# A change to a kernel

A Trainium2 kernel in raw Bass. Each change is traced through the code before it is run; then its result is given, and at the end why.

## The inputs

The reference program's inputs, by name, type and shape:

~~~text
dense_ctx: float32 [2048, 16]
ids: int32 [2048, 24]
tbl_0: float32 [125000, 16]
tbl_1: float32 [125000, 16]
tbl_2: float32 [125000, 16]
tbl_3: float32 [1250, 16]
tbl_4: float32 [12500, 16]
tbl_5: float32 [1250, 16]
tbl_6: float32 [12500, 16]
tbl_7: float32 [125000, 16]
tbl_8: float32 [125000, 16]
tbl_9: float32 [1000, 16]
tbl_10: float32 [125000, 16]
tbl_11: float32 [1250, 16]
tbl_12: float32 [12500, 16]
tbl_13: float32 [125000, 16]
tbl_14: float32 [125000, 16]
tbl_15: float32 [125000, 16]
tbl_16: float32 [125000, 16]
tbl_17: float32 [12500, 16]
tbl_18: float32 [12500, 16]
tbl_19: float32 [1000, 16]
tbl_20: float32 [125000, 16]
tbl_21: float32 [12500, 16]
tbl_22: float32 [125000, 16]
tbl_23: float32 [1000, 16]
W_top1: float32 [208, 512]
b_top1: float32 [512]
W_top2: float32 [512, 256]
b_top2: float32 [256]
W_top3: float32 [256, 1]
L0_rec_W0: float32 [576, 64]
L0_rec_W1: float32 [1536, 64]
L0_rec_W2: float32 [1536, 64]
~~~

## The kernel

This version passes the check below.

~~~python
from contextlib import ExitStack
import concourse.bass as bass
from concourse import mybir
F32 = mybir.dt.float32
BF16 = mybir.dt.bfloat16
I32 = mybir.dt.int32
U32 = mybir.dt.uint32
ALU = mybir.AluOpType
ACT = mybir.ActivationFunctionType
AX = mybir.AxisListType
B, F, D, H, DENSE = 2048, 24, 16, 64, 16
T1, T2 = 512, 256
TB = 128
TILES = B // TB
PAIRS = 2 * TILES
PB = TB // 2
COLS = PB * D
BLK = COLS // 2
BB = BLK // D
CH = COLS // 128
CB = 128 // D
PARTS = 3
KX = PARTS * F
SH = F // 2 + 1
SHC = 5
L0_ROWS = [SHC * F, SHC * F, 2 * F + F // 2]
FC = F // 2
GF = FC + 1
FC_STEPS = FC // 2
WIDE = [(1, 3, 5), (0, 1, 3, 5)]
WIDE_AT = sorted({*WIDE[0], *WIDE[1]})
GP = 4
def spread_schedule():
    a = [("two", 0, i) for i in range(FC_STEPS)]
    b = [("two", 1, i) for i in range(FC_STEPS)]
    s = [("one", i) for i in range(3)]
    full = [a[0], a[1], s[0], a[2], a[3], s[1], a[4], a[5], s[2]] + b
    return full, s, a + b
FULL, FIRST, LAST = spread_schedule()
PER_SLOT = len(FULL)
SPREADS = PER_SLOT - len(WIDE[0] + WIDE[1])
NZ = 5
PICKS = [FC * 128, 3 * SHC * F, F, 128]
class Slot:
    def __init__(self, q, r, number=None):
        self.q, self.r = q, r
        n = number
        self.one = n is None or n < PAIRS
        self.two = n is None or 1 <= n <= PAIRS
        self.gram = n is None or 2 <= n
        self.steps = FULL if self.one and self.two else FIRST if self.one else LAST if self.two else []
        self.split = n != 0 and (r % 2 == 0 or n == 1) and (n is None or n <= PAIRS - 4)
        self.turn = r % 2 == 1 and (n is None or n <= PAIRS - 3)
        self.group_ends = self.gram and (r - 2) % GP == GP - 1
        self.number = n
        self.done = 0 if n == 0 else q * PER_SLOT - (PER_SLOT - 3)
        self.spreads_done = 0 if n == 0 else q * SPREADS - (SPREADS - 3)
        self.spread_at = [p for p, step in enumerate(self.steps) if step[0] == "one" or step[2] not in WIDE[step[1]]]
    def nth(self, pos):
        return self.done + (pos + 1)
    def nth_of(self, *step):
        return self.nth(self.steps.index(step))
    def nth_spread(self, pos):
        return self.spreads_done + (self.spread_at.index(pos) + 1)
    def place(self, pos):
        return (self.spread_at.index(pos) + (self.number != 0)) % 2
    def buffer(self, pos):
        return (pos + (3 if self.number != 0 else 0)) % NZ
assert PER_SLOT % NZ == 0 and SPREADS % 2 == 0
def tower(nc, x):
    with ExitStack() as ctx:
        def sb(name, shape, dt=F32):
            return ctx.enter_context(nc.sbuf_tensor(name, shape, dt))
        def sem(name):
            return ctx.enter_context(nc.semaphore(name))
        w0a = sb("w0a", [SHC * F, 3, H])
        w0b = sb("w0b", [SHC * F, 3, H])
        w1 = sb("w1", [128, FC, H])
        w2 = sb("w2", [128, FC, H])
        wt1a = sb("wt1a", [2 * H, T1])
        wt1b = sb("wt1b", [H + DENSE, T1])
        wt2 = sb("wt2", [128, T1 // 128, T2])
        wt3 = sb("wt3", [128, T2 // 128])
        bt1 = sb("bt1", [128, T1 // 128])
        bt2 = sb("bt2", [128, T2 // 128])
        picks = sb("picks", [128, sum(PICKS)], BF16)
        at = [sum(PICKS[:n]) for n in range(len(PICKS) + 1)]
        spread_two = picks[0:KX, at[0]:at[1]].rearrange("k (c m) -> k c m", c=FC)
        spread_one = picks[0:KX, at[1]:at[2]].rearrange("k (c m) -> k c m", c=3)
        collect = picks[0:KX, at[2]:at[3]]
        ident = picks[:, at[3]:at[4]]
        fold = sb("fold", [128, H])
        own_row = sb("own_row", [128, CB])
        idx = sb("idx", [128, 2, F], I32)
        emb = sb("emb", [TB, 2, F, D])
        rest = sb("rest", [TB, F, D])
        parts = sb("parts", [TB, D, PARTS, F], BF16)
        x0s = sb("x0s", [KX, 2, TB * D], BF16)
        rep = sb("rep", [SHC * F, 2, COLS])
        prod = sb("prod", [128, NZ, 2, BLK])
        x1 = sb("x1", [128, 2, COLS])
        x2 = sb("x2", [128, COLS])
        x2t = sb("x2t", [128, CH, H])
        x0t = sb("x0t", [128, 2, CH, F])
        diag = sb("diag", [128, 2, CH, CB, 1 + F])
        sum1 = sb("sum1", [128, PAIRS * BB])
        gram = sb("gram", [128, GF, GP * PB])
        wide = sb("wide", [128, 2, len(WIDE_AT), 2, COLS])
        z12 = sb("z12", [2 * H, B])
        z0d = sb("z0d", [H + DENSE, B])
        h1 = [x1[:].rearrange("p a c -> p (a c)"),
              diag[:].rearrange("p a c b f -> p (a c b f)")[:, 0:4 * 512]]
        h2 = [x2[:, :], sb("h2b", [128, 1024])[:, :]] + [prod[:, n].rearrange("p b c -> p (b c)") for n in range(2)]
        y = sb("y", [128, 512])
        ps = [ctx.enter_context(nc.psum_tensor(f"spread{i}", [128, 2, BLK], F32)) for i in range(2)]
        acc1 = ctx.enter_context(nc.psum_tensor("acc1", [128, BLK], F32))
        acc2 = ctx.enter_context(nc.psum_tensor("acc2", [128, BLK], F32))
        misc = [ctx.enter_context(nc.psum_tensor(f"misc{i}", [128, BLK], F32)) for i in range(2)]
        weights_in = sem("weights_in")
        ids_in = [sem(f"ids_in{i}") for i in range(2)]
        gathered = [sem(f"gathered{i}") for i in range(2)]
        stored = sem("stored")
        w0_zeroed, w0_summed = sem("w0_zeroed"), sem("w0_summed")
        diag_ones, picks_done = sem("diag_ones"), sem("picks_done")
        hi_done, rest_done, mid_done, lo_done = sem("hi_done"), sem("rest_done"), sem("mid_done"), sem("lo_done")
        turned, turn_copied = sem("turned"), sem("turn_copied")
        rep_in = [sem(f"rep_in{i}") for i in range(2)]
        spread = sem("spread")
        multiplied = sem("multiplied")
        contracted = sem("contracted")
        acc1_summed, x1_copied, x2_copied = sem("acc1_summed"), sem("x1_copied"), sem("x2_copied")
        x0t_ready, x0t_copied = sem("x0t_ready"), sem("x0t_copied")
        diag_done = sem("diag_done")
        x2t_ready, x2t_copied = sem("x2t_ready"), sem("x2t_copied")
        gram_ready, gram_copied = sem("gram_ready"), sem("gram_copied")
        out2_ready, z12_copied, z0_copied = sem("out2_ready"), sem("z12_copied"), sem("z0_copied")
        x0_stored = sem("x0_stored")
        wide_in = [sem(f"wide_in{i}") for i in range(2)]
        mm1_ready, h1_done = sem("mm1_ready"), sem("h1_done")
        mm2_ready, h2_done = sem("mm2_ready"), sem("h2_done")
        mm3_ready, y_done = sem("mm3_ready"), sem("y_done")
        picks_f32 = prod[:].rearrange("p a b c -> p (a b c)")[:, 0:sum(PICKS)]
        loads = [
            (picks_f32, x["picks"]), (fold[:, :], x["fold"]), (own_row[:, :], x["own_row"]),
        ]
        w0s = x["w0_lower"].shape[0]
        loads += [(w0a[0:SHC * F, c, :], x["w0_upper"][c * SHC * F:(c + 1) * SHC * F, :]) for c in range(2)]
        loads += [(w0a[0:L0_ROWS[2], 2, :], x["w0_upper"][2 * SHC * F:w0s + F, :])]
        loads += [(w0b[F:SHC * F, 0, :], x["w0_lower"][0:(SHC - 1) * F, :]),
                  (w0b[0:SHC * F, 1, :], x["w0_lower"][(SHC - 1) * F:(2 * SHC - 1) * F, :]),
                  (w0b[0:L0_ROWS[2], 2, :], x["w0_lower"][(2 * SHC - 1) * F:w0s, :])]
        loads += [(w1[:, :, :], x["w1"].rearrange("(c p) o -> p c o", p=128))]
        loads += [(w2[:, :, :], x["w2"].rearrange("(c p) o -> p c o", p=128))]
        loads += [(wt1a[:, :], x["wt1"][H:3 * H, :]), (wt1b[0:H, :], x["wt1"][0:H, :]),
                  (wt1b[H:H + DENSE, :], x["wt1"][3 * H:3 * H + DENSE, :]),
                  (z0d[H:H + DENSE, :], x["dense_t"]), (wt2[:, :, :], x["wt2"].rearrange("(c p) n -> p c n", p=128)),
                  (wt3[:, :], x["wt3"]), (bt1[:, :], x["bt1"]), (bt2[:, :], x["bt2"])]
        ALL_LOADED = 16 * len(loads)
        def gathers_of(tile):
            return 16 * F * (tile // 2 + 1)
        def wide_loads(p):
            return 16 * 2 * len(WIDE_AT) * (p // 2 + 1)
        def rep_loads(p):
            return 16 * SHC * (p // 2 + 1)
        block = ctx.enter_context(nc.Block())
        @block.sync
        def _(sp):
            def fetch_ids(s, tile, before):
                sp.wait_ge(gathered[s], before)
                sp.dma_start(idx[:, s, :], x["ids"][bass.ds(tile * TB, TB), :]).then_inc(ids_in[s], 16)
            def store_x0(s, tile, gathered_value):
                sp.wait_ge(gathered[s], gathered_value)
                sp.dma_start(x["x0_rows"].rearrange("f (b d) -> b f d", d=D)[bass.ds(tile * TB, TB)], emb[:, s])\
                  .then_inc(x0_stored, 16)
                sp.wait_ge(x0_stored, tile * 16 + 16)
            def load_rep(p, parity):
                for k in range(SHC):
                    sp.dma_start(rep[k * F:(k + 1) * F, parity, :], x["x0_rows"][:, bass.ds(p * COLS, COLS)])\
                      .then_inc(rep_in[parity], 16)
            def load_wide(p, parity):
                rows = x["x0_rows"].rearrange("(i k h) n -> h i k n", k=2, h=2)
                for n, i in enumerate(WIDE_AT):
                    blocks = [blk for blk in range(2) if i in WIDE[blk]]
                    first, cols = blocks[0] * BLK, len(blocks) * BLK
                    for half in range(2):
                        src = rows[half, i:i + 1, :, bass.ds(p * COLS + first, cols)].broadcast_to([H, 2, cols])
                        sp.dma_start(wide[H * half:H * half + H, parity, n, :, first:first + cols], src)\
                          .then_inc(wide_in[parity], 16)
            for t in range(2):
                sp.dma_start(idx[:, t, :], x["ids"][t * TB:(t + 1) * TB, :]).then_inc(ids_in[t], 16)
            for dst, src in loads:
                sp.dma_start(dst, src).then_inc(weights_in, 16)
            store_x0(0, 0, gathers_of(0))
            load_rep(0, 0)
            fetch_ids(0, 2, gathers_of(0))
            load_rep(1, 1)
            load_wide(0, 0)
            load_wide(1, 1)
            store_x0(1, 1, gathers_of(1))
            sp.wait_ge(multiplied, 3)
            load_rep(2, 0)
            fetch_ids(1, 3, gathers_of(1))
            def slot_loads(p, r, tile, gathered_value, ids, last):
                sp.wait_ge(multiplied, p * PER_SLOT - (PER_SLOT - 3))
                load_wide(p, r % 2)
                if tile is not None:
                    s = (r // 2 + 1) % 2
                    store_x0(s, tile, gathered_value)
                if not last:
                    load_rep(p + 1, (r + 1) % 2)
                if ids:
                    fetch_ids(s, tile + 2, gathered_value)
            with sp.Fori(0, (PAIRS - 8) // 4) as i:
                for j in range(4):
                    odd = j % 2 == 1
                    slot_loads(i * 4 + (2 + j), (2 + j) % 4, i * 2 + (3 + j) // 2 if odd else None,
                               i * (16 * F) + 16 * F * ((3 + j) // 4 + 1), odd, False)
            for p in range(PAIRS - 6, PAIRS):
                tile = (p + 1) // 2 if p % 2 and p < PAIRS - 1 else None
                slot_loads(p, p % 4, tile, gathers_of(tile) if tile else None, False, p == PAIRS - 1)
            sp.wait_ge(y_done, 1)
            sp.dma_start(x["out"].rearrange("(n b) a -> n (b a)", n=4), y[0:128:32, :]).then_inc(stored, 16)
            sp.wait_ge(stored, 16)
        @block.gpsimd
        def _(pool):
            def gather(s, first, last):
                for f in range(first, last):
                    nc.gpsimd.indirect_dma_start(
                        out=emb[:, s, f, :], out_offset=None, in_=x["tables"][f],
                        in_offset=bass.IndirectOffsetOnAxis(ap=idx[:, s, f:f + 1].bitcast(U32), axis=0),
                    ).then_inc(gathered[s], 16)
            def diagonals(slot):
                q, s = slot.q, (slot.r - 1) % 2
                pool.wait_ge(x0t_copied, q)
                if slot.gram:
                    pool.wait_ge(gram_ready, q * 2 - 3)
                nc.gpsimd.tensor_tensor(
                    diag[:, s, :, :, 1:1 + F], x0t[:, s, :, :].unsqueeze(2).broadcast_to([128, CH, CB, F]),
                    own_row[:, :].unsqueeze(1).unsqueeze(3).broadcast_to([128, CH, CB, F]), ALU.mult,
                ).then_inc(diag_done, 1)
            for s in range(2):
                pool.wait_ge(ids_in[s], 16)
                gather(s, 0, F)
            pool.wait_ge(weights_in, ALL_LOADED)
            for s in range(2):
                nc.gpsimd.tensor_copy(diag[:, s, :, :, 0],
                                      own_row[:, :].unsqueeze(1).broadcast_to([128, CH, CB])).then_inc(diag_ones, 1)
            def slot_work(slot, fetch):
                s, half = slot.r // 2, slot.r % 2
                if fetch and half == 0:
                    if slot.number is None:
                        ids_value, rest_value = fetch
                    else:
                        t = slot.q // 2
                        ids_value, rest_value = 16 * ((t + 2) // 2 + 1), t + 1
                    pool.wait_ge(ids_in[s], ids_value)
                    pool.wait_ge(rest_done, rest_value)
                    pool.wait_ge(x0_stored, rest_value * 16)
                if slot.two:
                    diagonals(slot)
                if fetch:
                    gather(s, half * F // 2, (half + 1) * F // 2)
            slot_work(Slot(0, 0, 0), True)
            slot_work(Slot(1, 1, 1), True)
            with pool.Fori(0, (PAIRS - 8) // 4) as i:
                for j in range(4):
                    t0 = 1 + j // 2
                    slot_work(Slot(i * 4 + (2 + j), (2 + j) % 4),
                              (i * 16 + 16 * ((t0 + 2) // 2 + 1), i * 2 + (t0 + 1)))
            for n in range(PAIRS - 6, PAIRS + 1):
                slot_work(Slot(n, n % 4, n), n < PAIRS - 4)
        @block.scalar
        def _(act):
            copy = ACT.Copy
            def split_hi(s, gathered_value, turned_value):
                act.wait_ge(gathered[s], gathered_value)
                if turned_value is not None:
                    act.wait_ge(turned, turned_value)
                nc.scalar.activation(parts[:, :, 0, :].rearrange("p d f -> p f d"), emb[:, s, :, :], copy)\
                    .then_inc(hi_done, 1)
            def split_mid(rest_value):
                act.wait_ge(rest_done, rest_value)
                nc.scalar.activation(parts[:, :, 1, :].rearrange("p d f -> p f d"), rest[:, :, :], copy)\
                    .then_inc(mid_done, 1)
            def copy_turned(s, g, value):
                act.wait_ge(turned, value)
                nc.scalar.activation(
                    x0s[:, s, :].rearrange("k (b d) -> k d b", d=D)[:, g * 8:g * 8 + 8, :],
                    misc[g][0:KX, :].bitcast(BF16).rearrange("k (d b) -> k d b", b=TB), copy,
                ).then_inc(turn_copied, 1)
            def copy_x1(slot):
                act.wait_ge(acc1_summed, slot.q + 1)
                for blk in range(2):
                    for half in range(2):
                        c = nc.scalar.activation(x1[H * half:H * half + H, slot.r % 2, blk * BLK:(blk + 1) * BLK],
                                                 acc1[H * blk:H * blk + H, :], copy)
                c.then_inc(x1_copied, 1)
            def copy_x2(slot, blk):
                act.wait_ge(contracted, slot.nth_of("two", blk, FC_STEPS - 1))
                nc.scalar.activation(x2[:, blk * BLK:(blk + 1) * BLK], acc2[:, :], copy).then_inc(x2_copied, 1)
            def copy_gram(slot, part):
                q = slot.q
                act.wait_ge(gram_ready, q * 2 + (part - 3))
                cols = CH // 2 * CB
                first = (slot.r - 2) % GP * PB + part * cols
                nc.scalar.activation(
                    gram[:, :, first:first + cols].rearrange("p f (c b) -> p c b f", b=CB),
                    misc[part][:, 0:cols * GF].rearrange("p (c b f) -> p c b f", b=CB, f=GF), copy,
                ).then_inc(gram_copied, 1)
            def copy_sum1():
                z0 = z0d[0:H, :].rearrange("p (q k b) -> p k q b", k=2, b=BB)
                for k in range(2):
                    last = nc.scalar.activation(z0[:, k], sum1[H * k:H * k + H, :].rearrange("p (q b) -> p q b", b=BB), copy)
                last.then_inc(z0_copied, 1)
            def hidden1(nb):
                for m in range(T1 // 128):
                    n = nb * (T1 // 128) + m
                    act.wait_ge(mm1_ready, n + 1)
                    if m == 0 and nb >= 2:
                        act.wait_ge(mm2_ready, 2 * (nb - 1))
                    nc.scalar.activation(h1[nb % 2][:, m * 512:(m + 1) * 512], ps[n % 2][:, 0, :], ACT.Relu,
                                         bias=bt1[:, m:m + 1]).then_inc(h1_done, 1)
            def copy_out2(g):
                act.wait_ge(out2_ready, g + 1)
                for k in range(2):
                    half = GP * PB // 2
                    nc.scalar.activation(z12[H:2 * H, bass.ds(g * (GP * PB) + k * half, half)],
                                         misc[0][H * k:H * k + H, 0:half], copy)
                nc.scalar.activation(z12[0:H, bass.ds(g * (GP * PB), GP * PB)], gram[0:H, 0, :], copy)\
                    .then_inc(z12_copied, 1)
            def slot_work(slot, gathered_value, group):
                q, r = slot.q, slot.r
                tile_s = (1 if slot.number == 1 else r // 2 + 1) % 2
                if slot.split:
                    T = 1 if slot.number == 1 else None
                    split_hi(tile_s, gathered_value, 2 if T else q + 2)
                if slot.two:
                    act.wait_ge(x0t_ready, q)
                    if slot.number != 1:
                        act.wait_ge(diag_done, q - 1)
                    nc.scalar.activation(x0t[:, (r - 1) % 2, :, :], misc[0][:, 0:CH * F].rearrange("p (c f) -> p c f", f=F),
                                         copy).then_inc(x0t_copied, 1)
                if slot.gram:
                    act.wait_ge(x2t_ready, q - 1)
                    nc.scalar.activation(x2t[:, :, :], misc[1][:, :].rearrange("p (c o) -> p c o", o=H), copy)\
                        .then_inc(x2t_copied, 1)
                    if not slot.two:
                        hidden1(0)
                    copy_gram(slot, 0)
                if slot.split:
                    split_mid(2 if slot.number == 1 else T_of(slot))
                if slot.gram:
                    copy_gram(slot, 1)
                if slot.turn:
                    copy_turned(((r + 1) // 2) % 2, 0, q + 2)
                    copy_turned(((r + 1) // 2) % 2, 1, q + 3)
                if slot.two:
                    copy_x2(slot, 0)
                if slot.one:
                    copy_x1(slot)
                if slot.gram and not slot.two:
                    hidden1(1)
                if slot.group_ends:
                    copy_out2(group)
                if slot.two:
                    copy_x2(slot, 1)
            def T_of(slot):
                return slot.half + 2 if slot.half is not None else slot.q // 2 + 2
            act.wait_ge(weights_in, ALL_LOADED)
            nc.scalar.activation(picks[:, :], picks_f32, copy).then_inc(picks_done, 1)
            split_hi(0, gathers_of(0), None)
            split_mid(1)
            copy_turned(0, 0, 1)
            copy_turned(0, 1, 2)
            for n in (0, 1):
                slot = Slot(n, n, n)
                slot.half = None
                slot_work(slot, gathers_of(1), None)
            with act.Fori(0, (PAIRS - 4) // 4) as i:
                for j in range(4):
                    slot = Slot(i * 4 + (2 + j), (2 + j) % 4)
                    slot.half = i * 2 + (1 + j // 2)
                    slot_work(slot, i * (16 * F) + 16 * F * ((2 + j // 2) // 2 + 1), i)
            for n in range(PAIRS - 2, PAIRS + 2):
                slot = Slot(n, n % 4, n)
                slot.half = None
                slot_work(slot, None, PAIRS // GP - 1)
                if n == PAIRS:
                    copy_sum1()
            hidden1(2)
            hidden1(3)
        @block.vector
        def _(dve):
            def split_rest(s, hi_value):
                dve.wait_ge(hi_done, hi_value)
                nc.vector.tensor_tensor(rest[:, :, :], emb[:, s, :, :], parts[:, :, 0, :].rearrange("p d f -> p f d"),
                                        ALU.subtract).then_inc(rest_done, 1)
            def split_lo(mid_value):
                dve.wait_ge(mid_done, mid_value)
                nc.vector.tensor_tensor(parts[:, :, 2, :].rearrange("p d f -> p f d"), rest[:, :, :],
                                        parts[:, :, 1, :].rearrange("p d f -> p f d"), ALU.subtract)\
                    .then_inc(lo_done, 1)
            def product(slot, pos, step):
                nth = slot.nth(pos)
                if slot.number is None or nth - NZ > 0:
                    dve.wait_ge(contracted, nth - NZ)
                through_psum = pos in slot.spread_at
                if through_psum:
                    dve.wait_ge(spread, slot.nth_spread(pos))
                    src = ps[slot.place(pos)]
                dst = prod[:, slot.buffer(pos)]
                if step[0] == "one":
                    if step[1] == 0:
                        dve.wait_ge(rep_in[slot.r % 2], slot.rep_value)
                    rows = L0_ROWS[step[1]]
                    nc.vector.tensor_tensor(dst[0:rows].rearrange("p a c -> p (a c)"), src[0:rows].rearrange("p a c -> p (a c)"),
                                            rep[0:rows, slot.r % 2, :], ALU.mult).then_inc(multiplied, 1)
                else:
                    _, blk, i = step
                    if i == 0 and blk == 0:
                        dve.wait_ge(x1_copied, slot.q)
                    if not through_psum:
                        if i == WIDE[0][0] and blk == 0:
                            dve.wait_ge(wide_in[(slot.r - 1) % 2], slot.wide_value)
                        src = wide[:, (slot.r - 1) % 2, WIDE_AT.index(i), :, blk * BLK:(blk + 1) * BLK]
                    xx = x1[:, (slot.r - 1) % 2, blk * BLK:(blk + 1) * BLK].unsqueeze(1).broadcast_to([128, 2, BLK])
                    nc.vector.tensor_tensor(dst, src[:, :, :], xx, ALU.mult).then_inc(multiplied, 1)
            def sum_x1(slot):
                dve.wait_ge(contracted, slot.nth_of("one", 2))
                nc.vector.tensor_reduce(sum1[:, bass.ds(slot.q * BB, BB)], acc1[:, :].rearrange("p (b d) -> p b d", d=D),
                                        AX.X, ALU.add).then_inc(acc1_summed, 1)
            def slot_work(slot):
                T = None
                for pos, step in enumerate(slot.steps):
                    product(slot, pos, step)
                    if slot.split and pos == 2:
                        split_rest(slot.split_s, slot.split_value)
                    if slot.split and pos == 6:
                        split_lo(slot.split_value)
                    if slot.one and pos == (10 if slot.steps is FULL else 2):
                        sum_x1(slot)
            nc.vector.memset(w0b[0:F, 0, :], 0.0).then_inc(w0_zeroed, 1)
            dve.wait_ge(weights_in, ALL_LOADED)
            dve.wait_ge(w0_zeroed, 1)
            nc.vector.tensor_tensor(w0a[:, 0:2, :], w0a[:, 0:2, :], w0b[:, 0:2, :], ALU.add).then_inc(w0_summed, 1)
            nc.vector.tensor_tensor(w0a[0:L0_ROWS[2], 2, :], w0a[0:L0_ROWS[2], 2, :], w0b[0:L0_ROWS[2], 2, :], ALU.add)\
                .then_inc(w0_summed, 1)
            split_rest(0, 1)
            split_lo(1)
            for n in (0, 1):
                slot = Slot(n, n, n)
                slot.split_s, slot.split_value, slot.wide_value = 1, 2, wide_loads(0)
                slot.rep_value = rep_loads(n)
                slot_work(slot)
            with dve.Fori(0, (PAIRS - 4) // 4) as i:
                for j in range(4):
                    slot = Slot(i * 4 + (2 + j), (2 + j) % 4)
                    slot.split_s = (j // 2) % 2
                    slot.split_value = i * 2 + (3 + j // 2)
                    slot.wide_value = i * (2 * wide_loads(0)) + wide_loads(1 + j)
                    slot.rep_value = i * (2 * rep_loads(0)) + rep_loads(2 + j)
                    slot_work(slot)
            for n in range(PAIRS - 2, PAIRS + 2):
                slot = Slot(n, n % 4, n)
                slot.wide_value, slot.rep_value = wide_loads(n - 1), rep_loads(n)
                slot_work(slot)
            for nb in range(4):
                for m in range(2):
                    dve.wait_ge(mm2_ready, 2 * nb + m + 1)
                    nc.vector.tensor_scalar(h2[nb][:, m * 512:(m + 1) * 512], ps[m][:, 1, :], bt2[:, m:m + 1], 0.0,
                                            ALU.add, ALU.max).then_inc(h2_done, 1)
            dve.wait_ge(mm3_ready, 1)
            nc.vector.tensor_copy(y[:, :], acc1[:, :]).then_inc(y_done, 1)
        @block.tensor
        def _(pe):
            def turn(s_group, value):
                g = s_group
                if g == 0:
                    pe.wait_ge(lo_done, value)
                dst = misc[g][0:KX, :].bitcast(BF16)
                for k in range(8):
                    m = nc.tensor.transpose(dst[:, k * TB:(k + 1) * TB],
                                            parts[:, g * 8 + k, :, :].rearrange("b p f -> b (p f)"), ident[:, :])
                m.then_inc(turned, 1)
            def spread_into(slot, pos):
                step = slot.steps[pos]
                dst = ps[slot.place(pos)]
                if step[0] == "two":
                    _, blk, i = step
                    r = (slot.r - 1) % 4
                    base = (r % 2) * COLS + blk * BLK
                    for k in range(2):
                        m = nc.tensor.matmul(dst[:, k, :], spread_two[:, 2 * i + k, :],
                                             x0s[:, r // 2, base:base + BLK], start=True, stop=True)
                    m.then_inc(spread, 1)
                    return
                c, rows = step[1], L0_ROWS[step[1]]
                if c == 0 and slot.r % 2 == 0:
                    pe.wait_ge(turn_copied, slot.q + 2)
                base = (slot.r % 2) * COLS
                for blk in range(2):
                    m = nc.tensor.matmul(dst[0:rows, blk, :], spread_one[:, c, 0:rows],
                                         x0s[:, slot.r // 2, base + blk * BLK:base + (blk + 1) * BLK], start=True, stop=True)
                m.then_inc(spread, 1)
            def contract(slot, pos):
                step, z = slot.steps[pos], prod[:, slot.buffer(pos)]
                if step[0] == "one":
                    c, rows = step[1], L0_ROWS[step[1]]
                    if c == 0 and (slot.number is None or slot.number > 0):
                        pe.wait_ge(x1_copied, slot.q)
                    for blk in range(2):
                        m = nc.tensor.matmul(acc1[H * blk:H * blk + H, :], w0a[0:rows, c, :], z[0:rows, blk, :],
                                             start=c == 0, stop=c == 2)
                    m.then_inc(contracted, 1)
                    return
                _, blk, i = step
                if i == 0 and (blk == 1 or slot.number != 1):
                    pe.wait_ge(x2_copied, slot.q * 2 + (blk - 2))
                for k in range(2):
                    m = nc.tensor.matmul(acc2[H * k:H * k + H, :], w1[:, 2 * i + k, :], z[:, k, :],
                                         start=i == 0, stop=i == FC_STEPS - 1)
                m.then_inc(contracted, 1)
            def gram_before(slot):
                return slot.number >= PAIRS if slot.number is not None and slot.r % 2 == 0 else slot.r % 2 == 1 and slot.number != 1
            def collect_x0t(slot):
                r = (slot.r - 1) % 4
                if gram_before(slot):
                    pe.wait_ge(gram_copied, slot.q * 2 - 5)
                for c in range(CH):
                    base = (r % 2) * COLS + c * 128
                    m = nc.tensor.matmul(misc[0][:, c * F:(c + 1) * F], x0s[:, r // 2, base:base + 128], collect[:, :],
                                         start=True, stop=True)
                m.then_inc(x0t_ready, 1)
            def turn_x2(slot, blk):
                q = slot.q
                pe.wait_ge(x2_copied, q * 2 + (blk - 3))
                if blk == 0 and gram_before(slot):
                    pe.wait_ge(gram_copied, q * 2 - 4)
                half = CH // 2
                for c in range(blk * half, (blk + 1) * half):
                    m = nc.tensor.matmul(misc[1][:, c * H:(c + 1) * H], x2[:, c * 128:(c + 1) * 128], fold[:, :],
                                         start=True, stop=True)
                if blk == 1:
                    m.then_inc(x2t_ready, 1)
            def gram_of(slot, part):
                q, s = slot.q, slot.r % 2
                if part == 0:
                    pe.wait_ge(x2t_copied, q - 1)
                    pe.wait_ge(diag_done, q - 1)
                    if slot.two:
                        pe.wait_ge(x0t_copied, q)
                    else:
                        pe.wait_ge(gram_copied, q * 2 - 5)
                width = CB * GF
                for c in range(CH // 2):
                    for odd in range(2):
                        ch = part * (CH // 2) + c
                        m = nc.tensor.matmul(misc[part][H * odd:H * odd + H, c * width:(c + 1) * width], x2t[:, ch, :],
                                             diag[:, s, ch, :, FC * odd:FC * odd + GF], start=True, stop=True)
                m.then_inc(gram_ready, 1)
            def sum_group(slot):
                pe.wait_ge(gram_copied, slot.q * 2 - 2)
                if slot.turn:
                    pe.wait_ge(turn_copied, slot.q + 2)
                half = GP * PB // 2
                for c in range(FC):
                    for k in range(2):
                        m = nc.tensor.matmul(misc[0][H * k:H * k + H, 0:half], w2[:, c, :],
                                             gram[:, 1 + c, k * half:(k + 1) * half], start=c == 0, stop=c == FC - 1)
                m.then_inc(out2_ready, 1)
            def layer1(nb):
                if nb == 0:
                    pe.wait_ge(z0_copied, 1)
                if nb == 3:
                    pe.wait_ge(z12_copied, PAIRS // GP)
                cols = slice(nb * 512, (nb + 1) * 512)
                for m_ in range(4):
                    n = nb * 4 + m_
                    if n >= 2:
                        pe.wait_ge(h1_done, n - 1)
                    nc.tensor.matmul(ps[n % 2][:, 0, :], wt1a[:, m_ * 128:(m_ + 1) * 128], z12[:, cols], start=True, stop=False)
                    nc.tensor.matmul(ps[n % 2][:, 0, :], wt1b[:, m_ * 128:(m_ + 1) * 128], z0d[:, cols], start=False, stop=True)\
                        .then_inc(mm1_ready, 1)
            def slot_work(slot, after, lo_value, group=None):
                q = slot.q
                count = len(slot.steps)
                for pos in range(max(count, 1)):
                    if slot.steps:
                        pe.wait_ge(multiplied, slot.nth(pos))
                        if pos in slot.spread_at:
                            ahead = slot.spread_at.index(pos) + 2
                            if ahead < len(slot.spread_at):
                                spread_into(slot, slot.spread_at[ahead])
                            elif after.steps:
                                spread_into(after, after.spread_at[ahead - len(slot.spread_at)])
                        contract(slot, pos)
                    if pos == 0 and slot.two:
                        collect_x0t(slot)
                    if pos == 0 and slot.gram:
                        turn_x2(slot, 0)
                    if slot.gram and pos == (1 if count else 0):
                        turn_x2(slot, 1)
                        if not count:
                            layer1(0)
                    if slot.gram and pos == (3 if count else 0):
                        gram_of(slot, 0)
                    if slot.gram and pos == (4 if count else 0):
                        gram_of(slot, 1)
                        if not count:
                            layer1(1)
                    if slot.turn and pos == (7 if slot.number == 1 else 6):
                        if slot.gram:
                            pe.wait_ge(gram_copied, q * 2 - 3)
                        else:
                            pe.wait_ge(x0t_copied, q)
                        turn(0, lo_value)
                    if slot.turn and pos == (8 if slot.number == 1 else 7):
                        if slot.gram:
                            pe.wait_ge(gram_copied, q * 2 - 2)
                        turn(1, None)
                    if slot.group_ends and pos == (11 if count else 0):
                        sum_group(slot)
                    if slot.group_ends and count and pos == count - 1:
                        pe.wait_ge(z12_copied, group + 1)
            pe.wait_ge(weights_in, ALL_LOADED)
            pe.wait_ge(picks_done, 1)
            turn(0, 1)
            turn(1, None)
            pe.wait_ge(turn_copied, 2)
            first, second = Slot(0, 0, 0), Slot(1, 1, 1)
            spread_into(first, 0)
            spread_into(first, 1)
            pe.wait_ge(w0_summed, 2)
            slot_work(first, second, None)
            slot_work(second, Slot(2, 2, 2), 2)
            with pe.Fori(0, (PAIRS - 4) // 4) as i:
                for j in range(4):
                    slot_work(Slot(i * 4 + (2 + j), (2 + j) % 4), Slot(i * 4 + (3 + j), (3 + j) % 4),
                              i * 2 + ((3 + j) // 2 + 1), i)
            for n in range(PAIRS - 2, PAIRS + 2):
                slot_work(Slot(n, n % 4, n), Slot(n + 1, (n + 1) % 4, n + 1), None, PAIRS // GP - 1)
            def layer2(nb):
                pe.wait_ge(h1_done, 4 * nb + 4)
                if nb > 0:
                    pe.wait_ge(h2_done, 2 * nb)
                for m_ in range(2):
                    for k in range(4):
                        m = nc.tensor.matmul(ps[m_][:, 1, :], wt2[:, k, m_ * 128:(m_ + 1) * 128],
                                             h1[nb % 2][:, k * 512:(k + 1) * 512], start=k == 0, stop=k == 3)
                    m.then_inc(mm2_ready, 1)
            for nb in range(4):
                layer2(nb)
                if nb + 2 < 4:
                    layer1(nb + 2)
            pe.wait_ge(h2_done, 8)
            for k in range(2):
                for nb in range(4):
                    m = nc.tensor.matmul(acc1[32 * nb:32 * nb + 32, :], wt3[:, k:k + 1].broadcast_to([128, 32]),
                                         h2[nb][:, k * 512:(k + 1) * 512], start=k == 0, stop=k == 1)
            m.then_inc(mm3_ready, 1)
def selections(np):
    row_f = np.arange(KX) % F
    two = row_f[:, None, None] == (2 * np.arange(FC)[:, None] + np.arange(128)[None, :] // H)[None]
    m = np.arange(SHC * F)
    fields = [(m % F + SHC * c + m // F) % F for c in range(3)]
    one = np.stack([row_f[:, None] == f[None, :] for f in fields], axis=1)
    order = list(range(0, F, 2)) + list(range(1, F, 2))
    picks = np.zeros((128, sum(PICKS)), np.float32)
    picks[0:KX, 0:-128] = np.concatenate(
        [two.reshape(KX, -1), one.reshape(KX, -1), row_f[:, None] == np.array(order)[None, :]], axis=1)
    picks[:, -128:] = np.eye(128)
    own_row = np.zeros((128, CB), np.float32)
    own_row[:] = np.arange(128)[:, None] // D == np.arange(CB)[None, :]
    return {"picks": picks, "fold": np.concatenate([np.eye(H, dtype=np.float32)] * (128 // H)), "own_row": own_row}
def unordered_pairs():
    upper, lower = [], []
    for k in range(SH):
        for f in range(F if k < SH - 1 else F // 2):
            g = (f + k) % F
            upper.append(f * F + g)
            if k:
                lower.append(g * F + f)
    return upper, lower
def kernel(**inputs):
    import numpy as np
    import concourse.bacc as bacc
    from concourse.bass_utils import run_bass_kernel_spmd
    upper, lower = unordered_pairs()
    w0 = np.asarray(inputs["L0_rec_W0"])
    arrays = {
        "dense_t": np.ascontiguousarray(np.asarray(inputs["dense_ctx"]).T), "ids": inputs["ids"],
        "w0_upper": np.ascontiguousarray(w0[upper]), "w0_lower": np.ascontiguousarray(w0[lower]),
        "w1": inputs["L0_rec_W1"], "w2": inputs["L0_rec_W2"], "wt1": inputs["W_top1"], "wt2": inputs["W_top2"],
        "wt3": inputs["W_top3"].reshape(-1, 128).T, "bt1": inputs["b_top1"].reshape(-1, 128).T,
        "bt2": inputs["b_top2"].reshape(-1, 128).T,
    } | {f"table{f}": inputs[f"tbl_{f}"] for f in range(F)}
    arrays = {n: np.ascontiguousarray(a) for n, a in arrays.items()} | selections(np)
    nc = bacc.Bacc("TRN2", target_bir_lowering=False, num_devices=1)
    aps = {n: nc.dram_tensor(f"in_{n}", a.shape, mybir.dt.from_np(a.dtype), kind="ExternalInput").ap()
           for n, a in arrays.items()}
    aps["tables"] = [aps.pop(f"table{f}") for f in range(F)]
    aps["x0_rows"] = nc.dram_tensor("x0_rows", (F, B * D), F32, kind="Internal").ap()
    aps["out"] = nc.dram_tensor("out", (B, 1), F32, kind="ExternalOutput").ap()
    tower(nc, aps)
    r = run_bass_kernel_spmd(nc, [{f"in_{n}": a for n, a in arrays.items()}], core_ids=[0])
    return r.results[0]["out"]
~~~

## The check

Each version is built for the chip and then run in the instruction-level simulator with its race detector on. The run must end, and the outputs must be finite and agree with the reference within bounds. A version can fail by a data race, a semaphore race, a deadlock, NaN or inf, wrong values, a read of memory that it has not written, or a refusal by the build. The simulator fills memory that was never written with NaN and refuses most reads of bytes that still belong to an earlier tile. The race detector takes semaphore waits and drains, with what follows from them, as order. Queue order serves between TensorE's matmuls and transposes, except in the row-tile case below; on another engine it does not order a compute instruction's write after an earlier compute instruction's read, whatever the distance. It also counts as data races, when nothing orders them, two engines on one PSUM bank and 32-partition quadrant, reads included; two matmuls from different row tiles of one tiling mode into one bank and quadrant; and two Pool instructions in which different Q7 cores both read or both write the same 16 partitions, the cores being counted from each operand's start partition. A wait on an engine's compute instruction covers its earlier compute instructions. Most reads of SBUF or PSUM bytes last written under another tensor's name are refused, padding included.

## Change 1, to the kernel above

~~~diff
--- before.py
+++ after.py
@@ -23,22 +23,23 @@
 KX = PARTS * F
 SH = F // 2 + 1
 SHC = 5
-L0_ROWS = [SHC * F, SHC * F, 2 * F + F // 2]
+L0_ROWS = [SHC * F, SHC * F, (SH - 2 * SHC) * F]
 FC = F // 2
 GF = FC + 1
 FC_STEPS = FC // 2
-WIDE = [(1, 3, 5), (0, 1, 3, 5)]
+WIDE = [(1, 3, 4, 5), (1, 3, 5)]
 WIDE_AT = sorted({*WIDE[0], *WIDE[1]})
 GP = 4
 def spread_schedule():
-    a = [("two", 0, i) for i in range(FC_STEPS)]
-    b = [("two", 1, i) for i in range(FC_STEPS)]
+    a, b = [[("two", blk, i) for i in (0, 1, 2, 3, 4, 5)] for blk in range(2)]
     s = [("one", i) for i in range(3)]
-    full = [a[0], a[1], s[0], a[2], a[3], s[1], a[4], a[5], s[2]] + b
-    return full, s, a + b
+    full = [a[0], a[1], s[0], a[3], a[2], a[4], s[1], a[5], s[2], b[1], b[0], b[3], b[2], b[5], b[4]]
+    return full, s, [step for step in full if step[0] == "two"]
 FULL, FIRST, LAST = spread_schedule()
 PER_SLOT = len(FULL)
 SPREADS = PER_SLOT - len(WIDE[0] + WIDE[1])
+SUM_AT = 11
+LAG = 1
 NZ = 5
 PICKS = [FC * 128, 3 * SHC * F, F, 128]
 class Slot:
@@ -58,8 +59,8 @@
         self.spread_at = [p for p, step in enumerate(self.steps) if step[0] == "one" or step[2] not in WIDE[step[1]]]
     def nth(self, pos):
         return self.done + (pos + 1)
-    def nth_of(self, *step):
-        return self.nth(self.steps.index(step))
+    def of(self, *kind):
+        return [p for p, step in enumerate(self.steps) if step[:len(kind)] == kind]
     def nth_spread(self, pos):
         return self.spreads_done + (self.spread_at.index(pos) + 1)
     def place(self, pos):
@@ -143,12 +144,11 @@
         loads = [
             (picks_f32, x["picks"]), (fold[:, :], x["fold"]), (own_row[:, :], x["own_row"]),
         ]
-        w0s = x["w0_lower"].shape[0]
         loads += [(w0a[0:SHC * F, c, :], x["w0_upper"][c * SHC * F:(c + 1) * SHC * F, :]) for c in range(2)]
-        loads += [(w0a[0:L0_ROWS[2], 2, :], x["w0_upper"][2 * SHC * F:w0s + F, :])]
+        loads += [(w0a[0:L0_ROWS[2], 2, :], x["w0_upper"][2 * SHC * F:, :])]
         loads += [(w0b[F:SHC * F, 0, :], x["w0_lower"][0:(SHC - 1) * F, :]),
                   (w0b[0:SHC * F, 1, :], x["w0_lower"][(SHC - 1) * F:(2 * SHC - 1) * F, :]),
-                  (w0b[0:L0_ROWS[2], 2, :], x["w0_lower"][(2 * SHC - 1) * F:w0s, :])]
+                  (w0b[0:L0_ROWS[2] - F, 2, :], x["w0_lower"][(2 * SHC - 1) * F:, :])]
         loads += [(w1[:, :, :], x["w1"].rearrange("(c p) o -> p c o", p=128))]
         loads += [(w2[:, :, :], x["w2"].rearrange("(c p) o -> p c o", p=128))]
         loads += [(wt1a[:, :], x["wt1"][H:3 * H, :]), (wt1b[0:H, :], x["wt1"][0:H, :]),
@@ -296,7 +296,7 @@
                                                  acc1[H * blk:H * blk + H, :], copy)
                 c.then_inc(x1_copied, 1)
             def copy_x2(slot, blk):
-                act.wait_ge(contracted, slot.nth_of("two", blk, FC_STEPS - 1))
+                act.wait_ge(contracted, slot.nth(slot.of("two", blk)[-1]))
                 nc.scalar.activation(x2[:, blk * BLK:(blk + 1) * BLK], acc2[:, :], copy).then_inc(x2_copied, 1)
             def copy_gram(slot, part):
                 q = slot.q
@@ -417,16 +417,16 @@
                                             rep[0:rows, slot.r % 2, :], ALU.mult).then_inc(multiplied, 1)
                 else:
                     _, blk, i = step
-                    if i == 0 and blk == 0:
+                    if pos == slot.of("two")[0]:
                         dve.wait_ge(x1_copied, slot.q)
                     if not through_psum:
-                        if i == WIDE[0][0] and blk == 0:
+                        if pos == min(set(slot.of("two")) - set(slot.spread_at)):
                             dve.wait_ge(wide_in[(slot.r - 1) % 2], slot.wide_value)
                         src = wide[:, (slot.r - 1) % 2, WIDE_AT.index(i), :, blk * BLK:(blk + 1) * BLK]
                     xx = x1[:, (slot.r - 1) % 2, blk * BLK:(blk + 1) * BLK].unsqueeze(1).broadcast_to([128, 2, BLK])
                     nc.vector.tensor_tensor(dst, src[:, :, :], xx, ALU.mult).then_inc(multiplied, 1)
             def sum_x1(slot):
-                dve.wait_ge(contracted, slot.nth_of("one", 2))
+                dve.wait_ge(contracted, slot.nth(slot.of("one")[-1]))
                 nc.vector.tensor_reduce(sum1[:, bass.ds(slot.q * BB, BB)], acc1[:, :].rearrange("p (b d) -> p b d", d=D),
                                         AX.X, ALU.add).then_inc(acc1_summed, 1)
             def slot_work(slot):
@@ -437,13 +437,14 @@
                         split_rest(slot.split_s, slot.split_value)
                     if slot.split and pos == 6:
                         split_lo(slot.split_value)
-                    if slot.one and pos == (10 if slot.steps is FULL else 2):
+                    if slot.one and pos == (SUM_AT if slot.steps is FULL else 2):
                         sum_x1(slot)
             nc.vector.memset(w0b[0:F, 0, :], 0.0).then_inc(w0_zeroed, 1)
             dve.wait_ge(weights_in, ALL_LOADED)
             dve.wait_ge(w0_zeroed, 1)
             nc.vector.tensor_tensor(w0a[:, 0:2, :], w0a[:, 0:2, :], w0b[:, 0:2, :], ALU.add).then_inc(w0_summed, 1)
-            nc.vector.tensor_tensor(w0a[0:L0_ROWS[2], 2, :], w0a[0:L0_ROWS[2], 2, :], w0b[0:L0_ROWS[2], 2, :], ALU.add)\
+            last = L0_ROWS[2] - F
+            nc.vector.tensor_tensor(w0a[0:last, 2, :], w0a[0:last, 2, :], w0b[0:last, 2, :], ALU.add)\
                 .then_inc(w0_summed, 1)
             split_rest(0, 1)
             split_lo(1)
@@ -514,11 +515,12 @@
                     m.then_inc(contracted, 1)
                     return
                 _, blk, i = step
-                if i == 0 and (blk == 1 or slot.number != 1):
+                steps = slot.of("two", blk)
+                if pos == steps[0] and (blk == 1 or slot.number != 1):
                     pe.wait_ge(x2_copied, slot.q * 2 + (blk - 2))
                 for k in range(2):
                     m = nc.tensor.matmul(acc2[H * k:H * k + H, :], w1[:, 2 * i + k, :], z[:, k, :],
-                                         start=i == 0, stop=i == FC_STEPS - 1)
+                                         start=pos == steps[0], stop=pos == steps[-1])
                 m.then_inc(contracted, 1)
             def gram_before(slot):
                 return slot.number >= PAIRS if slot.number is not None and slot.r % 2 == 0 else slot.r % 2 == 1 and slot.number != 1
@@ -581,7 +583,7 @@
                     nc.tensor.matmul(ps[n % 2][:, 0, :], wt1a[:, m_ * 128:(m_ + 1) * 128], z12[:, cols], start=True, stop=False)
                     nc.tensor.matmul(ps[n % 2][:, 0, :], wt1b[:, m_ * 128:(m_ + 1) * 128], z0d[:, cols], start=False, stop=True)\
                         .then_inc(mm1_ready, 1)
-            def slot_work(slot, after, lo_value, group=None):
+            def slot_work(before, slot, after, lo_value, group=None):
                 q = slot.q
                 count = len(slot.steps)
                 for pos in range(max(count, 1)):
@@ -593,7 +595,14 @@
                                 spread_into(slot, slot.spread_at[ahead])
                             elif after.steps:
                                 spread_into(after, after.spread_at[ahead - len(slot.spread_at)])
-                        contract(slot, pos)
+                    if pos < LAG and before is not None:
+                        for late in ([pos] if count else range(LAG)):
+                            contract(before, len(before.steps) - LAG + late)
+                    if LAG <= pos < count:
+                        contract(slot, pos - LAG)
+                    if slot.number == 0 and pos == count - 1:
+                        for late in range(LAG):
+                            contract(slot, count - LAG + late)
                     if pos == 0 and slot.two:
                         collect_x0t(slot)
                     if pos == 0 and slot.gram:
@@ -631,14 +640,14 @@
             spread_into(first, 0)
             spread_into(first, 1)
             pe.wait_ge(w0_summed, 2)
-            slot_work(first, second, None)
-            slot_work(second, Slot(2, 2, 2), 2)
+            slot_work(None, first, second, None)
+            slot_work(None, second, Slot(2, 2, 2), 2)
             with pe.Fori(0, (PAIRS - 4) // 4) as i:
                 for j in range(4):
-                    slot_work(Slot(i * 4 + (2 + j), (2 + j) % 4), Slot(i * 4 + (3 + j), (3 + j) % 4),
+                    slot_work(Slot(i * 4 + (1 + j), (1 + j) % 4), Slot(i * 4 + (2 + j), (2 + j) % 4), Slot(i * 4 + (3 + j), (3 + j) % 4),
                               i * 2 + ((3 + j) // 2 + 1), i)
             for n in range(PAIRS - 2, PAIRS + 2):
-                slot_work(Slot(n, n % 4, n), Slot(n + 1, (n + 1) % 4, n + 1), None, PAIRS // GP - 1)
+                slot_work(Slot(n - 1, (n - 1) % 4, n - 1), Slot(n, n % 4, n), Slot(n + 1, (n + 1) % 4, n + 1), None, PAIRS // GP - 1)
             def layer2(nb):
                 pe.wait_ge(h1_done, 4 * nb + 4)
                 if nb > 0:
@@ -672,20 +681,17 @@
     own_row = np.zeros((128, CB), np.float32)
     own_row[:] = np.arange(128)[:, None] // D == np.arange(CB)[None, :]
     return {"picks": picks, "fold": np.concatenate([np.eye(H, dtype=np.float32)] * (128 // H)), "own_row": own_row}
-def unordered_pairs():
-    upper, lower = [], []
-    for k in range(SH):
-        for f in range(F if k < SH - 1 else F // 2):
-            g = (f + k) % F
-            upper.append(f * F + g)
-            if k:
-                lower.append(g * F + f)
+def unordered_pairs(np):
+    fields = np.arange(F)
+    shifted = [(fields + k) % F for k in range(SH)]
+    upper = np.concatenate([fields * F + g for g in shifted])
+    lower = np.concatenate([g * F + fields for g in shifted[1:-1]])
     return upper, lower
 def kernel(**inputs):
     import numpy as np
     import concourse.bacc as bacc
     from concourse.bass_utils import run_bass_kernel_spmd
-    upper, lower = unordered_pairs()
+    upper, lower = unordered_pairs(np)
     w0 = np.asarray(inputs["L0_rec_W0"])
     arrays = {
         "dense_t": np.ascontiguousarray(np.asarray(inputs["dense_ctx"]).T), "ids": inputs["ids"],
~~~

### Trace

1. Hunks in order.
 - `L0_ROWS[2]` goes 60 → (13−10)·24 = 72. `WIDE` becomes `(1,3,4,5)` and `(1,3,5)`. The step order is permuted. `SUM_AT=11` and `LAG=1` are new.
 - `nth_of` becomes `of`.
 - The weight loads drop `w0s`; the third `w0b` load has 48 rows.
 - `copy_x2`, the x1 and wide waits, and `sum_x1` take positions from `of`; the sum moves to 11.
 - The `w0a` sum covers 48 rows in column 2.
 - `contract` takes start/stop from positions on `acc2`.
 - PE `slot_work` gains `before` and contracts one position late.
 - `unordered_pairs` keeps all 24 rows of shift 12.

2. Schedule. `full` is a0 a1 s0 a3 a2 a4 s1 a5 s2 b1 b0 b3 b2 b5 b4, 15 steps, so `PER_SLOT % NZ == 0`. Wide steps number 4+3 = 7, so `SPREADS` stays 8, even. `spread_at` is [0,2,4,6,8,10,12,14]. LAST is a0 a1 a3 a2 a4 a5 b1 b0 b3 b2 b5 b4 with `spread_at` [0,3,7,9,11]. Slot 0 still has 3 steps, so `done = q*15-12` and `spreads_done = q*8-5` agree with the real counts.

3. Are the weights still right? Upper has 13·24 = 312 rows, lower 11·24 = 264. Upper column 2 takes rows 240..311, which is 72. Lower takes 96, then 120, then rows 216..263 into `w0b[0:48, 2, :]`. Column 2 holds shifts 10, 11, 12; the first 48 rows pair with the lower ones, and shift 12 carries both ordered pairs as separate rows. `selections` gives fields `(m % F + 10 + m // F) % F` for m < 72, and `rep` holds fields m % 24 there. Rows 48..119 of `w0b[:, 2]` are unwritten, but `w0b[0:last, 2, :]` stops at 48. Values and memory close.

4. Is 72 legal? Spread-one writes 72 PSUM partitions from partition 0, and `src[0:rows]` reads those same 72. The contraction has K=72 starting at partition 0, as K=120 already does, so no second row tile appears on `acc1`.

5. Does the lag lose or repeat a contraction? Slot 0: pos 1 contracts 0, pos 2 contracts 1, and then the `slot.number == 0` branch contracts 2: three. Slot 1 with `before=None`: positions 1..14 contract 0..13. Slot 2 (i=0, j=0) has `before=Slot(1,1)` and contracts its 14 at pos 0, with buffer (14+3)%5 = 2, the same buffer DVE used. A middle slot repeats this. Slot 32 contracts 31's 14, then its own 0..10. Slot 33 has count 0, and `range(LAG)` contracts `before` position 11. Total 3 + 31·15 + 12 = 480, the value `copy_x2(32,1)` waits for: 32·15−12+12 = 480. Each late contraction follows a `multiplied` wait for its product.

6. Can the product ring stall? DVE's product n waits `contracted` n−5; PE contracts n−5 once `multiplied` reaches n−4. There is slack of several products. The same wait closes overwriting a `prod` buffer that PE still reads.

7. Slot boundary for `acc2`. At slot q pos 0, PE contracts the last b step; ACT's `copy_x2(q-1,1)` waits for that count. At pos 1 PE contracts a0 after `x2_copied` 2q−2, and then `turn_x2(slot,1)` waits the same value. ACT needs nothing further from PE for that copy, even though it precedes the x0t copy on ACT. For b, position 9 is contracted in iteration 10 after `x2_copied` 2q−1; `copy_x2(q,0)` needs position 7, contracted in iteration 8. `steps[0]` and `steps[-1]` are (0,7) and (9,14), so b1 starts and b4 stops the second group. Slot 1 skips only its first blk 0 wait, when no earlier group exists.

8. `acc1`. s2 at position 8 is contracted in iteration 9. `sum_x1` after product 11 waits `contracted` nth(8); product 11 itself needs only position 6. ACT then copies x1. The next s0 contraction waits `x1_copied` q, so neither DVE nor ACT can still be reading the bank. In slot 0 the sum waits for 3, reached inside iteration 2. The x1 parity overwritten was last read by the preceding slot's products, and `acc1_summed` covers those earlier DVE instructions.

9. Spread banks and the turned copies. The spread two indices ahead is issued after `multiplied` for the product that read the same `ps` place. At pos 14 the spread goes to the next slot's s0, and for an even next slot it waits `turn_copied` q+2. The turns were issued at pos 6 and 7 (7 and 8 in slot 1), and `copy_turned` precedes `copy_x2(slot,0)` on ACT, so no cycle forms. That wait still comes before the even slot's pos 0 writes to `misc`; slot 32 uses `gram_copied` instead. Slot 31 feeds slot 32's positions 0 and 3 at its pos 12 and 14.

10. Wide buffer. `WIDE_AT` is [1,3,4,5], still four entries, so `wide_loads` holds. Field group 4 loads only columns 0..511, and only blk 0 reads it. The first wide position is 1 in both FULL and LAST, where the `wide_in` wait sits. Reloading waits `multiplied` p·15−12, past slot p−1, the last reader of that parity.

11. Group end, r = 1. `sum_group` is at pos 11; `copy_out2` follows `copy_x1` on ACT, which needs DVE product 11 and contraction 8. PE's pos 14 `z12_copied` wait precedes the late contraction, but only the following `copy_x2(slot,1)` needs that contraction. There is no loop.

12. Tail. Slot 33 contracts before `turn_x2` and `layer1(0)`. `copy_sum1` follows `copy_x2(32,1)`, which that contraction releases. `h2` in `prod` is written after `mm2_ready`, a later PE event than every contraction; the Trainium skill states that matmuls complete in program order.

13. No fault found. The riskiest access is the late contraction into `acc2` across the slot boundary, closed by `pe.wait_ge(x2_copied, slot.q * 2 + (blk - 2))` and by ACT's wait on the matching `contracted` count. A pass is the forecast.

Verdict before the run: it passes the check (chance of passing: 88 in 100).

### Result

The version passed the check.

## Why change 1 passed

A near version deadlocked:

~~~text
DeadlockException: Deadlock detected!
simulate(): machine quiescent with 46 timeline(s) still parked — deadlock:
  core 0 I-1044: parked on SemWait { wait: SyncWait { sync_type: semaphore, id: 121, ant_name: Some("acc1_summed"), wait_mode: sem_ge_imm, wait_value: Some(1), wait_reg: None }, receive_overhead_ns: 8 }
  core 0 I-1379: parked on SemWait { wait: SyncWait { sync_type: semaphore, id: 120, ant_name: Some("contracted"), wait_mode: sem_ge_imm, wait_value: Some(3), wait_reg: None }, receive_overhead_ns: 7 }
[cut]
~~~

From that version to this one:

~~~diff
--- before.py
+++ after.py
@@ -601,4 +601,7 @@
                     if LAG <= pos < count:
                         contract(slot, pos - LAG)
+                    if slot.number == 0 and pos == count - 1:
+                        for late in range(LAG):
+                            contract(slot, count - LAG + late)
                     if pos == 0 and slot.two:
                         collect_x0t(slot)
@@ -639,5 +642,5 @@
             pe.wait_ge(w0_summed, 2)
             slot_work(None, first, second, None)
-            slot_work(first, second, Slot(2, 2, 2), 2)
+            slot_work(None, second, Slot(2, 2, 2), 2)
             with pe.Fori(0, (PAIRS - 4) // 4) as i:
                 for j in range(4):
~~~

The easiest place to break is the end of slot 0. `LAG = 1` moves each contraction behind the next product, while slot 0's `sum_x1` waits on DVE for `slot.nth(slot.of("one")[-1])`, which is 3, before DVE goes on to slot 1.

In the near version `slot_work(first, second, Slot(2, 2, 2), 2)` left slot 0's third contraction to slot 1's position 0. PE reaches it there only after `pe.wait_ge(multiplied, slot.nth(pos))`, with value 3+1 = 4. The fourth product stands behind `sum_x1` on DVE, and also waits `x1_copied` 1. So contraction 3 needs product 4, and product 4 needs contraction 3. The message fits: one wait is parked on `contracted` 3, likely DVE's `sum_x1`, and one on `acc1_summed` 1, likely ACT's `copy_x1`. PE's wait is not in the printed lines.

This version runs `contract(slot, count - LAG + late)` under `slot.number == 0 and pos == count - 1`. That comes after `multiplied` 3 alone, and `None` as `before` keeps slot 1 from repeating it. Full slots need no such tail: the sum follows product 11, and position 8 is contracted at iteration 9. The deciding rule comes from the code: a wait must not depend on an event queued behind itself.

On a chip. No chip run of this version is shown, and a pass in the simulator leaves that open.

The trace in hindsight. The forecast was right. Steps 5 and 8 decided it: the `slot.number == 0` branch issues the third contraction, and the sum's wait for 3 is met inside iteration 2. Step 13 ranked the `acc2` slot boundary as riskiest; the near run shows that the slot 0 tail was the nearer danger, though the trace had closed it. The recount agrees on 312 and 264 weight rows, seven wide steps, buffer 2 for position 14, and 480 contractions in all. Step 11 overstates with "only": in the next slot, DVE's product at position 4 also waits for that late contraction, through its `contracted` wait five back. Nothing that `copy_out2` needs stands behind it, so the conclusion of no loop holds. The result settles, in the simulator only, the doubts about the `acc2` boundary, the spread places and the group end.

To carry over. When a consumer is delayed behind the next producer step, check each short first or last slot: a wait on the delayed result must not sit ahead of the producer step that now releases it.
